# A change to a kernel

A Trainium2 kernel in raw Bass. Each change is traced through the code before it is run; then its result is given, and at the end why.

## The inputs

From the reference program:

~~~python
kernel_name = 'mk_xattn_seq_d2_seqx_r4_06a0a1'
~~~

The reference program's inputs, by name, type and shape:

~~~text
x: float32 [8, 100, 512]
ctx_2048: float32 [8, 361, 512]
mask_BxS2_bf1: bool [8, 361]
L0_xattn_ln1_scale: float32 [512]
L0_xattn_ln1_offset: float32 [512]
L0_xattn_wq1: float32 [512, 2048]
L0_xattn_bq1: float32 [2048]
L0_xattn_wk1: float32 [512, 2048]
L0_xattn_bk1: float32 [2048]
L0_xattn_wv1: float32 [512, 2048]
L0_xattn_bv1: float32 [2048]
L0_xattn_wo1: float32 [2048, 512]
L0_xattn_bo1: float32 [512]
L0_xattn_bias_k1: float32 [1, 1, 16, 128]
L0_xattn_bias_v1: float32 [1, 1, 16, 128]
L0_xattn_ln2_scale: float32 [512]
L0_xattn_ln2_offset: float32 [512]
L0_xattn_wq2: float32 [512, 2048]
L0_xattn_bq2: float32 [2048]
L0_xattn_wk2: float32 [512, 2048]
L0_xattn_bk2: float32 [2048]
L0_xattn_wv2: float32 [512, 2048]
L0_xattn_bv2: float32 [2048]
L0_xattn_wo2: float32 [2048, 512]
L0_xattn_bo2: float32 [512]
L0_xattn_bias_k2: float32 [1, 1, 16, 128]
L0_xattn_bias_v2: float32 [1, 1, 16, 128]
L0_xattn_ln_mlp_scale: float32 [512]
L0_xattn_ln_mlp_offset: float32 [512]
L0_xattn_w_fc1: float32 [512, 2048]
L0_xattn_b_fc1: float32 [2048]
L0_xattn_w_fc2: float32 [2048, 512]
L0_xattn_b_fc2: float32 [512]
L1_xattn_ln1_w: float32 [512]
L1_xattn_ln1_b: float32 [512]
L1_xattn_q_w: float32 [512, 512]
L1_xattn_q_b: float32 [512]
L1_xattn_k_w: float32 [512, 512]
L1_xattn_k_b: float32 [512]
L1_xattn_v_w: float32 [512, 512]
L1_xattn_v_b: float32 [512]
L1_xattn_cproj_w: float32 [512, 512]
L1_xattn_cproj_b: float32 [512]
L1_xattn_ln2_w: float32 [512]
L1_xattn_ln2_b: float32 [512]
L1_xattn_fc_w: float32 [512, 2048]
L1_xattn_fc_b: float32 [2048]
L1_xattn_proj_w: float32 [2048, 512]
L1_xattn_proj_b: float32 [512]
~~~

## The kernel

This version passes the check below. Parts that the changes do not touch are left out, as marked.

~~~python
from contextlib import ExitStack
import concourse.bass as bass
from concourse import mybir
ALU = mybir.AluOpType
ACT = mybir.ActivationFunctionType
F32 = mybir.dt.float32
F32R = mybir.dt.float32r
U8 = mybir.dt.uint8
P = 128
BATCH, LQ, LK, D = 8, 100, 361, 512
NB = BATCH // 2
ROWS = NB * LQ
LT = LK + 1
DC = D // P
TC = 3
TK = [P, P, LT - 2 * P]
HEADS0 = 16
INNER = HEADS0 * P
HG = 4
GROUPS = HEADS0 // HG
UNITS = NB * HG
HD1 = 32
RING = 8
STAGE = 4
MLP_F = 8
MLP_STEPS = INNER // P // MLP_F
SCALE0 = float(P) ** -0.5
SCALE1 = float(HD1) ** -0.5
# ... lines 29 to 35 stand in the diff
ATT0_BASE = [0, GROUPS * len(ATT0_TILES)]
MLP_BASE = [2 * GROUPS * len(ATT0_TILES), HALF_TILES - MLP_STEPS * len(MLP_TILES)]
# ... lines 38 to 58 left out
    return at
def build(nc, T, out):
# ... lines 61 to 74 stand in the diff
        def sem(name):
            return ctx.enter_context(nc.semaphore(name))
        big = sb("big", [P, 2 * ROWS * DC], F32)
        scratch = big[:, 0:DC * ROWS]
        xT = big[:, DC * ROWS:].rearrange("p (c n) -> p c n", c=DC)
        raw_ctx = big[:, 0:2 * NAT].rearrange("p (b t d) -> p b t d", b=2, t=TC)
        centred = scratch.rearrange("p (c n) -> p c n", c=DC)
        p0_all = scratch.rearrange("p (b n) -> p b n", b=NB)
        xio = scratch[:, 0:2 * D].rearrange("p (s d) -> p s d", s=2)
        mask01 = scratch[:, 0:2 * LT].rearrange("p (b n) -> p b n", b=2)
        mask_off = scratch[:, 2 * LT:4 * LT].rearrange("p (b n) -> p b n", b=2)
# ... lines 86 to 89 left out
        ctxT = sb("ctxT", [P, 2, 2, TRA], F32R)
        ctxN = sb("ctxN", [P, 2, NAT], F32R)
        kT = sb("kT", [P, 2, 2, LT], F32R)
        PW = TC * P
        prob = sb("prob", [P, 3, PW], F32)
        pT = sb("pT", [P, 2, 2, TC * ROWS], F32R)
        U = sb("U", [P, 2, DC * HG * ROWS], F32R)
        part = sb("part", [P, 2, 2, ROWS], F32R)
        tmp = sb("tmp", [P, 2, ROWS], F32)
        p0_row = sb("p0_row", [1, ROWS], F32)
        mask_u8 = sb("mask_u8", [P, 2, LK], U8)
        cols = sb("cols", [P, ncol_tiles * P], F32)
# ... lines 102 to 110 stand in the diff
        bank = [ctx.enter_context(nc.psum_tensor(f"bank{i}", [P, 512], F32)) for i in range(8)]
        class S:
            pass
        S.cols_in = sem("cols_in")
        S.cols_cleared = sem("cols_cleared")
        S.ident_cleared = sem("ident_cleared")
        S.ident_ready = sem("ident_ready")
        S.cols_mm = sem("cols_mm")
        S.cols_ready = sem("cols_ready")
        S.prob_cleared = sem("prob_cleared")
        S.mean_ready = sem("mean_ready")
        S.extra_a = sem("extra_a")
        S.extra_ready = sem("extra_ready")
        S.raw_cleared = sem("raw_cleared")
        S.c_mm = sem("c_mm")
        S.c_hi = sem("c_hi")
        S.c_lo = sem("c_lo")
# ... lines 128 to 134 stand in the diff
        S.out_copied = sem("out_copied")
# ... lines 136 to 146 stand in the diff
        S.q_lo = sem("q_lo")
        S.k_mm = sem("k_mm")
        S.k_hi = sem("k_hi")
        S.k_lo = sem("k_lo")
        S.k_col = sem("k_col")
        S.s_mm = sem("s_mm")
        S.nm_ready = sem("nm_ready")
        S.exp_ready = sem("exp_ready")
        S.rden_ready = sem("rden_ready")
        S.p_ready = sem("p_ready")
        S.t_mm = sem("t_mm")
        S.pt_hi = sem("pt_hi")
        S.pt_lo = sem("pt_lo")
        S.u_mm = sem("u_mm")
        S.u_hi = sem("u_hi")
        S.u_lo = sem("u_lo")
        S.v_tmp = sem("v_tmp")
        S.v_hi = sem("v_hi")
        S.v_lo = sem("v_lo")
        S.x_add = sem("x_add")
        S.p0_add = sem("p0_add")
        S.p0_ready = sem("p0_ready")
        S.m_gelu = sem("m_gelu")
        S.m_hi = sem("m_hi")
        S.m_lo = sem("m_lo")
        S.m_add = sem("m_add")
        S.mask_a = sem("mask_a")
        S.mask_ready = sem("mask_ready")
        S.qz_ready = sem("qz_ready")
        S.q1_hi = sem("q1_hi")
        S.q1_lo = sem("q1_lo")
        S.k1_mm = sem("k1_mm")
        S.k1_hi = sem("k1_hi")
        S.k1_lo = sem("k1_lo")
        S.v1_mm = sem("v1_mm")
# ... lines 182 to 188 stand in the diff
        S.p1_ready = sem("p1_ready")
        S.t1_mm = sem("t1_mm")
        S.pt1_hi = sem("pt1_hi")
        S.pt1_lo = sem("pt1_lo")
        S.a_mm = sem("a_mm")
        S.a_hi = sem("a_hi")
        S.a_lo = sem("a_lo")
        S.c_add = sem("c_add")
        S.p1_cleared = sem("p1_cleared")
        S.w_in = [sem(f"w_in{k}") for k in range(STAGE)]
# ... lines 199 to 204 stand in the diff
        START = 1
        def split_mms(eng, dst, parts_l, parts_r, first, last):
            order = [(0, 0), (0, 1), (1, 0)]
            for n, (a, b) in enumerate(order):
                mm = eng.matmul(dst, parts_l[a], parts_r[b], start=first and n == 0,
                                stop=last and n == len(order) - 1)
# ... lines 211 to 216 stand in the diff
            return [ring[:, k % RING, p_, :] for p_ in range(2)]
        def w_cols(k, c):
            return [w[:, c * P:(c + 1) * P] for w in w_slot(k)]
        def ctxT_c(buf, c, t0=0, t1=LT):
# ... lines 221 to 231 left out
        T0 = {t: k for k, t in enumerate(ATT0_TILES)}
# ... lines 233 to 235 left out
        U1 = NB * HEADS0
        def ready(n, k):
            return n + (STAGE + k + 1)
        def done(n, k):
            return START + n + (RING + k + 1)
        L0 = [{k: T[f"L0_xattn_{k}{n}"] for k in ("wq", "wk", "wv", "wo")} for n in (1, 2)]
        mlp = [(T["L0_xattn_w_fc1"], T["L0_xattn_w_fc2"], "L0_xattn_b_fc1", ACT.Gelu),
               (T["L1_xattn_fc_w"], T["L1_xattn_proj_w"], "L1_xattn_fc_b", ACT.Gelu_apprx_tanh)]
        L1W = {"q": T["L1_xattn_q_w"], "k": T["L1_xattn_k_w"], "v": T["L1_xattn_v_w"], "c": T["L1_xattn_cproj_w"]}
        def column_tile(w, n):
# ... lines 246 to 267 stand in the diff
            for t, group in enumerate(COLUMNS):
# ... lines 269 to 288 left out
            def load_tile(n, k, src):
# ... lines 290 to 292 left out
                dst = stage[:, k % STAGE, :]
                if src.shape[1] == DC:
                    dst = dst.rearrange("p (c n) -> p c n", c=DC)
                else:
# ... lines 297 to 311 stand in the diff
                    it, n = att0_step(half, layer, g)
# ... lines 313 to 322 left out
                    sp.wait_ge(S.cols_ready, 1)
                    sp.wait_ge(S.w_done, reached)
                    load_ctxT(half, 1, 1)
                    load_tiles(range(0, RING))
# ... lines 327 to 344 stand in the diff
                    _, n = mlp_step(half, m, st)
                    for k, (kind, f) in enumerate(MLP_TILES):
                        load_tile(n, k, (column_tile(wa, st * MLP_F + f) if kind == "a"
                                         else row_tile(wb, st * MLP_F + f)))
            sp.wait_ge(S.c_out[0], START + 32 * (BATCH // 2))
# ... lines 350 to 401 left out
        def _(pool):
# ... lines 403 to 443 left out
            with pool.Fori(0, 2) as half:
# ... lines 445 to 448 left out
                pool.wait_ge(S.cols_ready, 1)
                pool.wait_ge(S.x_add, reached)
                for p_ in range(2):
                    nc.gpsimd.memset(f32(q_masked[:, p_, :]), 0.0).then_inc(S.qz_ready, 1)
# ... lines 453 to 463 stand in the diff
                    pool.wait_ge(S.cols_ready, 1)
                    pool.wait_ge(S.mask_in[b % 2], reached)
                    nc.gpsimd.tensor_scalar(mask01[0:LQ, b % 2, 1:LT], mask_u8[0:LQ, b % 2, :], 1.0, 1.0,
                                            ALU.mult, ALU.mult).then_inc(S.mask_a, 1)
# ... lines 468 to 482 left out
        def _(pe):
# ... lines 484 to 514 left out
            def x_out(half):
                pe.wait_ge(S.m_add, START + (half + 1) * (2 * MLP_STEPS * DC))
                for b in range(NB):
                    if b >= 2:
                        pe.wait_ge(S.out_copied, START + half * NB + b - 1)
                    for c in range(DC):
                        mm = pe.transpose(bank[6 + b % 2][0:LQ, c * P:(c + 1) * P],
                                          xT[:, c, b * LQ:(b + 1) * LQ], ident[:])
# ... lines 523 to 540 stand in the diff
                    B = it * UNITS
                    for h in range(HG):
                        pe.wait_ge(S.w_ready, ready(n, T0["q", h]))
# ... lines 544 to 549 stand in the diff
                    def keys(u):
                        b, h = divmod(u, HG)
# ... lines 552 to 558 stand in the diff
                            pe.wait_ge(S.k_lo, B + u - 1)
                        for c in range(DC):
                            mm = split_mms(pe, bank[u % 2][:, 0:LT], w_cols(T0["k", h], c),
                                           ctxT_c(b % 2, c), c == 0, c == DC - 1)
                        mm.then_inc(S.w_done if b == NB - 1 else S.k_mm, 1)
# ... lines 564 to 576 left out
                    def transpose_p(u):
                        pe.wait_ge(S.p_ready, B + u + 1)
                        if u >= 2:
                            pe.wait_ge(S.pt_lo, B + u - 1)
                        for t in range(TC):
# ... lines 582 to 613 stand in the diff
                        mm.then_inc(S.w_done, 1)
                    def project(h):
                        pe.wait_ge(S.w_ready, ready(n, T0["o", h]))
# ... lines 617 to 622 left out
                        mm.then_inc(S.w_done, 1)
                    for s in STEPS0:
                        if s < UNITS:
                            keys(s)
                        if 1 <= s <= UNITS:
# ... lines 628 to 636 stand in the diff
            def mlp_block(half, m):
                with pe.Fori(0, MLP_STEPS) as st:
                    M, n = mlp_step(half, m, st)
# ... lines 640 to 645 stand in the diff
                    def down(f):
                        pe.wait_ge(S.m_hi, M * MLP_F + f + 1)
                        pe.wait_ge(S.m_lo, M * MLP_F + f + 1)
                        if f == 0:
                            pe.wait_ge(S.m_add, START + M * DC)
# ... lines 651 to 658 left out
            def attention1(half):
                n = half * HALF_TILES + ATT1_BASE
                for j in range(4):
                    pe.wait_ge(S.w_ready, ready(n, T1["q", j]))
# ... lines 663 to 668 stand in the diff
                def values(b):
# ... lines 670 to 676 stand in the diff
                        if t == 2:
                            pe.wait_ge(S.v1_lo, half * (NB * TC) + b * TC + 1)
                        last_use = b == NB - 1 and t == TC - 1
                        for c in range(DC):
                            mm = split_mms(pe, bank[6 + t % 2][0:TK[t], :], ctxT_c(b % 2, c, t * P, t * P + TK[t]),
# ... lines 682 to 686 left out
                def keys(s):
# ... lines 688 to 694 left out
                    for c in range(DC):
                        mm = split_mms(pe, bank[s % 2][:, 0:LT], w_cols(T1["k", j], c), ctxT_c(b % 2, c),
                                       c == 0, c == DC - 1)
                    mm.then_inc(S.w_done if b == NB - 1 else S.k1_mm, 1)
                def logits(u):
                    s, i = divmod(u, HG)
# ... lines 701 to 707 stand in the diff
                def transpose_p(u):
                    pe.wait_ge(S.p1_ready, half * U1 + u + 1)
                    pe.wait_ge(S.pt1_lo, START + half * U1 + max(u - 1, 0))
                    for t in range(TC):
                        mm = pe.transpose(bank[4 + u % 2][:, t * LQ:(t + 1) * LQ],
                                          prob[0:LQ, u % 3, t * P:(t + 1) * P], ident[0:LQ, 0:LQ])
                    mm.then_inc(S.t1_mm, 1)
                def apply_p(s):
                    b, j = divmod(s, 4)
                    vb = v1[b % 2]
                    pe.wait_ge(S.pt1_hi, half * U1 + (s + 1) * HG)
                    pe.wait_ge(S.pt1_lo, START + half * U1 + (s + 1) * HG)
                    seen = min((s + 2) // 4 + 1, NB) * TC
                    pe.wait_ge(S.v1_hi, half * (NB * TC) + seen)
                    pe.wait_ge(S.v1_lo, half * (NB * TC) + seen)
                    pe.wait_ge(S.a_lo, START + half * (G1 * HG) + max(s - 1, 0) * HG)
                    for t in range(TC):
                        K = TK[t]
                        mm = split_mms(pe, bank[6 + s % 2][:, 0:ROWS],
                                       [vb[0:K, p_, t * D + j * P:t * D + (j + 1) * P] for p_ in range(2)],
                                       [pT[0:K, s % 2, p_, t * ROWS:(t + 1) * ROWS] for p_ in range(2)],
                                       t == 0, t == TC - 1)
                    mm.then_inc(S.a_mm, 1)
# ... lines 731 to 767 left out
        def _(act):
            def high(dst, src, bias=0.0):
                return nc.scalar.activation(dst, src, ACT.Identity, bias=bias)
            act.wait_ge(S.cols_ready, 1)
            with act.Fori(0, BATCH // 2) as i:
                for b in range(2):
# ... lines 774 to 780 stand in the diff
                        high(U[:, 0, a:a + LT], bank[b * DC + c][:, 0:LT]).then_inc(S.c_hi, 1)
# ... lines 782 to 806 stand in the diff
                    B = it * UNITS
                    def head_col(name, h):
                        return cols[:, bass.ds(g * HG + (col[f"L0_xattn_{name}{layer + 1}"] + h), 1)]
# ... lines 810 to 826 left out
                    def p_turned(u):
# ... lines 828 to 832 left out
                        high(dst, bank[4 + u % 2][:, 0:TC * LQ].rearrange("p (t n) -> p t n", t=TC))\
                            .then_inc(S.pt_hi, 1)
                    def exponent(u):
                        act.wait_ge(S.nm_ready, B + u + 1)
# ... lines 837 to 849 stand in the diff
                        if s >= 2:
# ... lines 851 to 863 stand in the diff
                with act.Fori(0, MLP_STEPS) as st:
# ... lines 865 to 878 left out
            def attention1(half):
# ... lines 880 to 903 left out
                def p_turned(u):
                    s, i = divmod(u, HG)
                    act.wait_ge(S.t1_mm, START + half * U1 + u + 1)
                    dst = pT[:, s % 2, 0, :].rearrange("p (t n) -> p t n", t=TC)[:, :, i * LQ:(i + 1) * LQ]
# ... lines 908 to 914 stand in the diff
                def applied(s):
                    b, j = divmod(s, 4)
                    act.wait_ge(S.a_mm, half * G1 + s + 1)
                    for i in range(HG):
                        r, a = slice(i * HD1, (i + 1) * HD1), j * ROWS + b * LQ
                        high(attnT[r, 0, a:a + LQ], bank[6 + s % 2][r, i * LQ:(i + 1) * LQ],
                             cols[r, col["L1_xattn_v_b"] + j:col["L1_xattn_v_b"] + j + 1]).then_inc(S.a_hi, 1)
# ... lines 922 to 946 left out
        def _(dve):
            def low(dst, src, bias, hi):
                return nc.vector.scalar_tensor_tensor(out=dst, in0=src, scalar=bias, in1=f32(hi),
                                                      op0=ALU.add, op1=ALU.subtract)
            def rest(dst, src, hi):
# ... lines 952 to 960 stand in the diff
            dve.wait_ge(S.cols_ready, 1)
            for layer in range(2):
# ... lines 963 to 969 stand in the diff
                                        cols[:, bv:bv + HEADS0], ALU.subtract).then_inc(S.extra_ready, 1)
            dve.wait_ge(S.extra_ready, 4)
            dve.wait_ge(S.prob_cleared, 1)
            with dve.Fori(0, BATCH // 2) as i:
# ... lines 974 to 980 stand in the diff
                        a = o + NAT + c * LT
                        rest(U[:, 1, a:a + LT], bank[b * DC + c][:, 0:LT], U[:, 0, a:a + LT]).then_inc(S.c_lo, 1)
# ... lines 983 to 988 left out
            def x_out(half):
                for b in range(NB):
# ... lines 991 to 993 left out
                    nc.vector.tensor_copy(xio[0:LQ, b % 2, :], bank[6 + b % 2][0:LQ, :]).then_inc(S.out_copied, 1)
            def add_to_x(added):
                for c in range(DC):
                    nc.vector.tensor_tensor(xT[:, c, :], xT[:, c, :], bank[2 + c][:, 0:ROWS], ALU.add)\
# ... lines 998 to 1031 stand in the diff
                reached = dve.to_reg((li + 1) * DC)
                dve.wait_ge(S.cols_ready, 1)
                dve.wait_ge(S.ln_bias, reached)
            def attention0(half, layer):
                with dve.Fori(0, GROUPS) as g:
# ... lines 1037 to 1066 left out
                    def p_turned(u):
                        b, h = divmod(u, HG)
                        dve.wait_ge(S.pt_hi, B + u + 1)
                        hi, lo = (pT[:, b % 2, p_, :].rearrange("p (t n) -> p t n", t=TC)[:, :, h * LQ:(h + 1) * LQ]
# ... lines 1071 to 1084 stand in the diff
                        if 1 <= s <= UNITS:
                            maximum(s - 1)
                        if s >= 2:
# ... lines 1088 to 1096 stand in the diff
                            dve.wait_ge(S.p0_ready, START + (it + 1) * NB)
                        if h >= 2:
# ... lines 1099 to 1126 left out
            def attention1(half):
# ... lines 1128 to 1142 left out
                def keys(s):
                    b, j = divmod(s, 4)
                    dve.wait_ge(S.k1_hi, half * G1 + s + 1)
                    low(kT[:, s % 2, 1, :], bank[s % 2][:, 0:LT],
                        cols[:, col["L1_xattn_k_b"] + j:col["L1_xattn_k_b"] + j + 1], kT[:, s % 2, 0, :])\
# ... lines 1148 to 1166 stand in the diff
                    nc.vector.reciprocal(r, d).then_inc(S.rden1_ready, 1)
                    dve.wait_ge(S.rden1_ready, half * U1 + u + 1)
                    x = prob[0:LQ, u % 3, 1:LT]
                    nc.vector.tensor_scalar(x, x, r, None, ALU.mult).then_inc(S.p1_ready, 1)
# ... lines 1171 to 1177 left out
                def applied(s):
                    b, j = divmod(s, 4)
                    for i in range(HG):
                        r, a = slice(i * HD1, (i + 1) * HD1), j * ROWS + b * LQ
                        dve.wait_ge(S.a_hi, half * (G1 * HG) + s * HG + i + 1)
                        low(attnT[r, 1, a:a + LQ], bank[6 + s % 2][r, i * LQ:(i + 1) * LQ],
                            cols[r, col["L1_xattn_v_b"] + j:col["L1_xattn_v_b"] + j + 1], attnT[r, 0, a:a + LQ])\
                            .then_inc(S.a_lo, 1)
# ... lines 1186 to 1241 left out
~~~

## The check

Each version is built for the chip and then run in the instruction-level simulator with its race detector on. The run must end, and the outputs must be finite and agree with the reference within bounds. A version can fail by a data race, a semaphore race, a deadlock, NaN or inf, wrong values, a read of memory that it has not written, or a refusal by the build. The simulator fills memory that was never written with NaN and refuses most reads of bytes that still belong to an earlier tile.

## Change 1, to the kernel above

~~~diff
--- before.py
+++ after.py
@@ -29,7 +29,7 @@
 EPS = 1e-5
 FMAX = 3.4028234663852886e38
 ATT0_TILES = ([("q", h) for h in range(HG)] + [("k", h) for h in range(HG)]
-              + [("v", 0), ("v", 1), ("o", 0), ("v", 2), ("o", 1), ("v", 3), ("o", 2), ("o", 3)])
+              + [("v", 0), ("v", 1), ("v", 2), ("o", 0), ("v", 3), ("o", 1), ("o", 2), ("o", 3)])
 MLP_TILES = [("a", 0)] + [t for f in range(1, MLP_F) for t in (("a", f), ("b", f - 1))] + [("b", MLP_F - 1)]
 ATT1_TILES = [(m, j) for m in "qvkc" for j in range(4)]
 HALF_TILES = 2 * GROUPS * len(ATT0_TILES) + 2 * MLP_STEPS * len(MLP_TILES) + len(ATT1_TILES)
@@ -61,14 +61,14 @@
     col = column_table()
     ncol_tiles = len(COLUMNS)
     col_dmas = sum(len(g) for g in COLUMNS)
-    norms = [("L0_xattn_ln1_scale", "L0_xattn_ln1_offset", "L0_xattn_bo1"),
-             ("L0_xattn_ln2_scale", "L0_xattn_ln2_offset", "L0_xattn_bo2"),
-             ("L0_xattn_ln_mlp_scale", "L0_xattn_ln_mlp_offset", "L0_xattn_b_fc2"),
-             ("L1_xattn_ln1_w", "L1_xattn_ln1_b", "L1_xattn_cproj_b"),
-             ("L1_xattn_ln2_w", "L1_xattn_ln2_b", "L1_xattn_proj_b")]
+    norms = [("L0_xattn_ln1_scale", "L0_xattn_ln1_offset", "L0_xattn_bo1", ACT.Exp),
+             ("L0_xattn_ln2_scale", "L0_xattn_ln2_offset", "L0_xattn_bo2", ACT.Exp),
+             ("L0_xattn_ln_mlp_scale", "L0_xattn_ln_mlp_offset", "L0_xattn_b_fc2", ACT.Gelu),
+             ("L1_xattn_ln1_w", "L1_xattn_ln1_b", "L1_xattn_cproj_b", ACT.Exp),
+             ("L1_xattn_ln2_w", "L1_xattn_ln2_b", "L1_xattn_proj_b", ACT.Gelu_apprx_tanh)]
     NORMS = len(norms)
     NAT, TRA = TC * D, DC * LT
-    ctx_dram = nc.dram_tensor("ctx_parts", [BATCH, 2, P, NAT + TRA], F32, kind="Internal").ap()
+    ctx_dram = nc.dram_tensor("ctx_parts", [BATCH, P, 2, NAT + TRA], F32, kind="Internal").ap()
     with ExitStack() as ctx:
         def sb(name, shape, dt):
             return ctx.enter_context(nc.sbuf_tensor(name, shape, dt))
@@ -102,9 +102,9 @@
         extra_k = sb("extra_k", [P, 2, HEADS0, 2], F32R)
         extra_v = sb("extra_v", [P, 2, HEADS0], F32)
         ident = sb("ident", [P, P], F32)
-        mean_w = sb("mean_w", [P, P], F32R)
+        mean_w = sb("mean_w", [P, P], F32)
         stat = sb("stat", [P, 16], F32)
-        nmax, denom, rden, eps = stat[:, 0:3], stat[:, 3:6], stat[:, 6:9], stat[:, 9:10]
+        nmax, denom, rden, eps, table_load = stat[:, 0:3], stat[:, 3:6], stat[:, 6:9], stat[:, 9:10], stat[:, 10:12]
         q_masked = U
         attnT = qT
         v1 = [ctxN, hT]
@@ -128,7 +128,6 @@
         S.w_hi = sem("w_hi")
         S.w_ready = sem("w_ready")
         S.w_done = sem("w_done")
-        S.ctxN_in = sem("ctxN_in")
         S.x_mm = sem("x_mm")
         S.x_ready = sem("x_ready")
         S.out_mm = sem("out_mm")
@@ -136,11 +135,11 @@
         S.ln_hi = sem("ln_hi")
         S.ln_lo = sem("ln_lo")
         S.ln_mm = sem("ln_mm")
+        S.ln_var = sem("ln_var")
         S.ln_cent = sem("ln_cent")
         S.ln_sq = sem("ln_sq")
         S.ln_std = sem("ln_std")
         S.ln_rstd = sem("ln_rstd")
-        S.ln_norm = sem("ln_norm")
         S.ln_y = sem("ln_y")
         S.ln_bias = sem("ln_bias")
         S.q_hi = sem("q_hi")
@@ -182,7 +181,6 @@
         S.v1_hi = sem("v1_hi")
         S.v1_lo = sem("v1_lo")
         S.s1_mm = sem("s1_mm")
-        S.s1_masked = sem("s1_masked")
         S.nm1_ready = sem("nm1_ready")
         S.exp1_ready = sem("exp1_ready")
         S.rden1_ready = sem("rden1_ready")
@@ -199,6 +197,7 @@
         S.raw_in = [sem(f"raw_in{b}") for b in range(2)]
         S.c_out = [sem(f"c_out{b}") for b in range(2)]
         S.ctxT_in = [sem(f"ctxT_in{b}") for b in range(2)]
+        S.ctxN_in = [sem(f"ctxN_in{c}") for c in range(DC)]
         S.x_in = [sem(f"x_in{b}") for b in range(2)]
         S.out_saved = [sem(f"out_saved{b}") for b in range(2)]
         S.mask_in = [sem(f"mask_in{b}") for b in range(2)]
@@ -211,6 +210,8 @@
             return mm
         def f32(ap):
             return ap.bitcast(F32)
+        def by_chunk(natural):
+            return natural.rearrange("p (c t k) -> p t c k", c=DC, t=TC)
         def hT_c(part_, c):
             return hT[:, part_, c * ROWS:(c + 1) * ROWS]
         def w_slot(k):
@@ -246,22 +247,23 @@
             return w.rearrange("(c p) n -> p c n", p=P)[:, :, bass.ds(n * P, P)]
         def row_tile(w, n):
             return w.rearrange("(r p) n -> p r n", p=P)[:, bass.ds(n, 1), :]
-        def x_complete(l, half):
+        def x_complete(l, half, c):
             if l == 0:
                 return S.x_ready, half * NB + NB
             if l in (1, 2):
-                return S.x_add, START + (half * 2 + l) * (GROUPS * DC)
+                return S.x_add, START + (half * 2 + l) * (GROUPS * DC) - DC + c + 1
             if l == 3:
-                return S.m_add, START + (half * 2 + 1) * (MLP_STEPS * DC)
-            return S.c_add, half * DC + DC
+                return S.m_add, START + (half * 2 + 1) * (MLP_STEPS * DC) - DC + c + 1
+            return S.c_add, half * DC + c + 1
         STEPS0 = range(UNITS + 2)
-        def apply_at(s):
-            return (s - 6) // HG if s >= 6 and (s - 6) % HG == 0 else None
+        APPLY = {(b + 1) * HG + 2: [(b, c) for c in range(DC)] for b in range(NB - 2)}
+        APPLY[UNITS] = [(NB - 2, 0), (NB - 2, 1)]
+        APPLY[UNITS + 1] = [(NB - 2, 2), (NB - 2, 3)] + [(NB - 1, c) for c in range(DC)]
         block = ctx.enter_context(nc.Block())
         @block.sync
         def _(sp):
             for semaphore in (S.c_hi, S.c_lo, *S.c_out, S.x_mm, S.x_add, S.k_mm, S.u_mm, S.v_tmp, S.p0_ready, S.t_mm,
-                              S.m_gelu, S.m_add, *S.out_saved, S.out_copied, S.mask_ready, S.s1_masked, S.pt1_lo,
+                              S.m_gelu, S.m_add, *S.out_saved, S.out_copied, S.mask_ready, S.nm1_ready, S.pt1_lo,
                               S.a_lo, S.t1_mm):
                 sp.sem_inc(semaphore, START)
             sp.wait_ge(S.cols_cleared, 1)
@@ -297,15 +299,12 @@
                     dst = dst.rearrange("p (r n) -> p r n", r=1)
                 sp.dma_start(dst, src).then_inc(S.w_in[k % STAGE], 16)
             def load_ctxT(half, b, buf):
-                for p_ in range(2):
-                    sp.dma_start(f32(ctxT[:, buf, p_, :]),
-                                 ctx_dram[bass.ds(half * NB + b, 1), p_, :, NAT:NAT + TRA]
-                                 .rearrange("o p n -> p (o n)")).then_inc(S.ctxT_in[buf], 16)
-            def load_ctxN(half, b):
-                for p_ in range(2):
-                    sp.dma_start(f32(ctxN[:, p_, :]),
-                                 ctx_dram[bass.ds(half * NB + b, 1), p_, :, 0:NAT]
-                                 .rearrange("o p n -> p (o n)")).then_inc(S.ctxN_in, 16)
+                sp.dma_start(f32(ctxT[:, buf]), ctx_dram[bass.ds(half * NB + b, 1), :, :, NAT:NAT + TRA]
+                             .rearrange("o p s n -> p (o s) n")).then_inc(S.ctxT_in[buf], 16)
+            def load_ctxN(half, b, c):
+                sp.dma_start(f32(ctxN[:, :, c * PW:(c + 1) * PW]),
+                             ctx_dram[bass.ds(half * NB + b, 1), :, :, c * PW:(c + 1) * PW]
+                             .rearrange("o p s n -> p (o s) n")).then_inc(S.ctxN_in[c], 16)
             def attention0(half, layer):
                 w = L0[layer]
                 with sp.Fori(0, GROUPS) as g:
@@ -327,18 +326,20 @@
                     reached = sp.to_reg(START + it * (NB * DC))
                     sp.wait_ge(S.cols_ready, 1)
                     sp.wait_ge(S.u_mm, reached)
-                    load_ctxN(half, 0)
+                    for c in range(DC):
+                        load_ctxN(half, 0, c)
                     load_tiles(range(RING, len(ATT0_TILES)))
                     for b in range(1, NB):
-                        if b >= 2:
-                            reached = sp.to_reg(START + it * ((NB - 1) * HG) + (b - 1) * HG)
+                        if b + 1 < NB:
+                            reached = sp.to_reg(START + it * ((NB - 1) * HG) + b * HG)
                             sp.wait_ge(S.cols_ready, 1)
                             sp.wait_ge(S.k_mm, reached)
-                            load_ctxT(half, b, b % 2)
-                        reached = sp.to_reg(START + it * (NB * DC) + b * DC)
-                        sp.wait_ge(S.cols_ready, 1)
-                        sp.wait_ge(S.u_mm, reached)
-                        load_ctxN(half, b)
+                            load_ctxT(half, b + 1, (b + 1) % 2)
+                        for c in range(DC):
+                            reached = sp.to_reg(START + it * (NB * DC) + (b - 1) * DC + c + 1)
+                            sp.wait_ge(S.cols_ready, 1)
+                            sp.wait_ge(S.u_mm, reached)
+                            load_ctxN(half, b, c)
             def mlp_loads(half, m):
                 wa, wb = mlp[m][:2]
                 with sp.Fori(0, MLP_STEPS) as st:
@@ -453,11 +454,11 @@
                 n = half * HALF_TILES + ATT1_BASE
                 for k in range(8):
                     split_tile(n, k)
-                pool.wait_ge(S.ln_hi, (half * NORMS + 4) * (3 * DC))
-                pool.wait_ge(S.ln_lo, (half * NORMS + 4) * (3 * DC))
+                pool.wait_ge(S.ln_hi, (half * NORMS + 4) * DC)
+                pool.wait_ge(S.ln_lo, (half * NORMS + 4) * DC)
                 def convert_mask(b):
                     if b >= 2:
-                        reached = pool.to_reg(half * U1 + (b - 1) * HEADS0)
+                        reached = pool.to_reg(START + half * U1 + (b - 1) * HEADS0)
                         pool.wait_ge(S.cols_ready, 1)
                         pool.wait_ge(S.nm1_ready, reached)
                     reached = pool.to_reg(half * 32 + (b // 2 + 1) * 16)
@@ -523,18 +524,17 @@
                     mm.then_inc(S.out_mm, 1)
             def layer_norm(half, l):
                 li = half * NORMS + l
-                for q in range(2):
-                    for c in range(DC):
-                        pe.wait_ge(S.ln_hi, li * (3 * DC) + q * DC + c + 1)
-                        pe.wait_ge(S.ln_lo, li * (3 * DC) + q * DC + c + 1)
-                        for p_ in range(2):
-                            mm = pe.matmul(bank[q][:, 0:ROWS], mean_w[:], hT_c(p_, c),
-                                           start=(c == 0 and p_ == 0), stop=(c == DC - 1 and p_ == 1))
-                    mm.then_inc(S.ln_mm, 1)
-                reached = pe.to_reg(li * (3 * DC) + 3 * DC)
-                pe.wait_ge(S.cols_ready, 1)
-                pe.wait_ge(S.ln_hi, reached)
-                pe.wait_ge(S.ln_lo, li * (3 * DC) + 3 * DC)
+                for c in range(DC):
+                    pe.wait_ge(*x_complete(l, half, c))
+                    mm = pe.matmul(bank[0][:, 0:ROWS], mean_w[:], xT[:, c, :], start=c == 0, stop=c == DC - 1)
+                mm.then_inc(S.ln_mm, 1)
+                for c in range(DC):
+                    pe.wait_ge(S.ln_sq, li * DC + c + 1)
+                    pe.matmul(bank[1][:, 0:ROWS], mean_w[:], tmp[:, c % 2, :], start=c == 0, stop=c == DC - 1)\
+                      .then_inc(S.ln_var, 1)
+            def norm_ready(half, l, c):
+                pe.wait_ge(S.ln_hi, (half * NORMS + l) * DC + c + 1)
+                pe.wait_ge(S.ln_lo, (half * NORMS + l) * DC + c + 1)
             def attention0(half, layer):
                 with pe.Fori(0, GROUPS) as g:
                     it, n = att0_step(half, layer, g)
@@ -544,6 +544,8 @@
                         if h >= 2:
                             pe.wait_ge(S.q_lo, it * HG + h - 1)
                         for c in range(DC):
+                            if h == 0:
+                                norm_ready(half, layer, c)
                             mm = split_mms(pe, bank[h % 2][:, 0:ROWS], w_cols(T0["q", h], c),
                                            [hT_c(0, c), hT_c(1, c)], c == 0, c == DC - 1)
                         mm.then_inc(S.w_done, 1)
@@ -552,7 +554,7 @@
                         if b == 0:
                             pe.wait_ge(S.w_ready, ready(n, T0["k", h]))
                         if h == 0:
-                            pe.wait_ge(S.ctxT_in[b % 2], half * (18 * 32) + (layer * 8 + b // 2 + 1) * 32 + g * 64)
+                            pe.wait_ge(S.ctxT_in[b % 2], half * (18 * 16) + (layer * 8 + b // 2 + 1) * 16 + g * 32)
                         if u < 2:
                             pe.wait_ge(S.q_lo, it * HG + 3 + u)
                         else:
@@ -582,32 +584,31 @@
                             mm = pe.transpose(bank[4 + u % 2][:, t * LQ:(t + 1) * LQ],
                                               prob[0:LQ, u % 3, t * P:(t + 1) * P], ident[0:LQ, 0:LQ])
                         mm.then_inc(S.t_mm, 1)
-                    def apply_p(b):
-                        pe.wait_ge(S.pt_hi, B + (b + 1) * HG)
-                        pe.wait_ge(S.pt_lo, B + (b + 1) * HG)
-                        pe.wait_ge(S.ctxN_in, half * (32 * 32) + (layer * 16 + b + 1) * 32 + g * (NB * 32))
-                        for c in range(DC):
-                            m = b * DC + c
-                            if m < 2:
-                                pe.wait_ge(S.v_tmp, START + it * HG)
-                            else:
-                                pe.wait_ge(S.u_lo, it * (NB * DC) + m - 1)
-                            for t in range(TC):
-                                K = TK[t]
-                                mm = split_mms(
-                                    pe, bank[6 + c % 2][:, 0:ROWS],
-                                    [ctxN[0:K, p_, t * D + c * P:t * D + (c + 1) * P] for p_ in range(2)],
-                                    [pT[0:K, b % 2, p_, t * ROWS:(t + 1) * ROWS] for p_ in range(2)],
-                                    t == 0, t == TC - 1)
-                            mm.then_inc(S.u_mm, 1)
+                    def apply_p(b, c):
+                        if c == 0:
+                            pe.wait_ge(S.pt_hi, B + (b + 1) * HG)
+                            pe.wait_ge(S.pt_lo, B + (b + 1) * HG)
+                        pe.wait_ge(S.ctxN_in[c], half * (32 * 16) + (layer * 16 + b + 1) * 16 + g * (NB * 16))
+                        m = b * DC + c
+                        if m < 2:
+                            pe.wait_ge(S.v_tmp, START + it * HG)
+                        else:
+                            pe.wait_ge(S.u_lo, it * (NB * DC) + m - 1)
+                        for t in range(TC):
+                            K = TK[t]
+                            mm = split_mms(pe, bank[6 + c % 2][:, 0:ROWS],
+                                           [ctxN[0:K, p_, (c * TC + t) * P:(c * TC + t + 1) * P] for p_ in range(2)],
+                                           [pT[0:K, b % 2, p_, t * ROWS:(t + 1) * ROWS] for p_ in range(2)],
+                                           t == 0, t == TC - 1)
+                        mm.then_inc(S.u_mm, 1)
                     def values(h):
                         pe.wait_ge(S.w_ready, ready(n, T0["v", h]))
-                        if h == 0:
-                            pe.wait_ge(S.u_hi, (it + 1) * (NB * DC))
-                            pe.wait_ge(S.u_lo, (it + 1) * (NB * DC))
                         if h >= 2:
                             pe.wait_ge(S.v_tmp, START + it * HG + h - 1)
                         for c in range(DC):
+                            if h == 0:
+                                pe.wait_ge(S.u_hi, it * (NB * DC) + (NB - 1) * DC + c + 1)
+                                pe.wait_ge(S.u_lo, it * (NB * DC) + (NB - 1) * DC + c + 1)
                             a = (c * HG + h) * ROWS
                             mm = split_mms(pe, bank[6 + h % 2][:, 0:ROWS], w_cols(T0["v", h], c),
                                            [U[:, p_, a:a + ROWS] for p_ in range(2)], c == 0, c == DC - 1)
@@ -628,9 +629,8 @@
                             logits(s - 1)
                         if s >= 2:
                             transpose_p(s - 2)
-                        if apply_at(s) is not None:
-                            apply_p(apply_at(s))
-                    apply_p(NB - 1)
+                        for b, c in APPLY.get(s, []):
+                            apply_p(b, c)
                     for k in range(RING, len(ATT0_TILES)):
                         m, h = ATT0_TILES[k]
                         (values if m == "v" else project)(h)
@@ -640,6 +640,8 @@
                     def up(f):
                         pe.wait_ge(S.m_gelu, START + M * MLP_F + max(f - 1, 0))
                         for c in range(DC):
+                            if f == 0:
+                                norm_ready(half, 2 * m + 2, c)
                             mm = split_mms(pe, bank[f % 2][:, 0:ROWS], w_cols(TM["a", f], c),
                                            [hT_c(0, c), hT_c(1, c)], c == 0, c == DC - 1)
                         return mm
@@ -663,6 +665,8 @@
                     if j >= 2:
                         pe.wait_ge(S.q1_lo, half * 16 + (j - 1) * HG)
                     for c in range(DC):
+                        if j == 0:
+                            norm_ready(half, 3, c)
                         mm = split_mms(pe, bank[j % 2][:, 0:ROWS], w_cols(T1["q", j], c),
                                        [hT_c(0, c), hT_c(1, c)], c == 0, c == DC - 1)
                     mm.then_inc(S.w_done, 1)
@@ -670,7 +674,7 @@
                     if b == 0:
                         for j in range(4):
                             pe.wait_ge(S.w_ready, ready(n, T1["v", j]))
-                    pe.wait_ge(S.ctxT_in[b % 2], half * (18 * 32) + (17 + b // 2) * 32)
+                    pe.wait_ge(S.ctxT_in[b % 2], half * (18 * 16) + (17 + b // 2) * 16)
                     if b:
                         pe.wait_ge(S.a_lo, START + half * (G1 * HG) + (4 * b - 2) * HG)
                     for t in range(TC):
@@ -701,7 +705,7 @@
                     b, j = divmod(s, 4)
                     pe.wait_ge(S.k1_hi, half * G1 + s + 1)
                     pe.wait_ge(S.k1_lo, half * G1 + s + 1)
-                    pe.wait_ge(S.s1_masked, START + half * U1 + max(u - 1, 0))
+                    pe.wait_ge(S.nm1_ready, START + half * U1 + max(u - 1, 0))
                     a = (j * HG + i) * ROWS + b * LQ
                     split_mms(pe, bank[2 + u % 2][0:LQ, 0:LT], [q_masked[:, p_, a:a + LQ] for p_ in range(2)],
                               [kT[:, s % 2, p_, :] for p_ in range(2)], True, True).then_inc(S.s1_mm, 1)
@@ -774,7 +778,8 @@
                     o = b * (U.shape[2] // 2)
                     act.wait_ge(S.raw_in[b], i * (16 * TC) + 16 * TC)
                     act.wait_ge(S.c_out[b], START + i * 32)
-                    high(U[:, 0, o:o + NAT], raw_ctx[:, b].rearrange("p t d -> p (t d)")).then_inc(S.c_hi, 1)
+                    high(by_chunk(U[:, 0, o:o + NAT]), raw_ctx[:, b].rearrange("p t (c k) -> p t c k", c=DC))\
+                        .then_inc(S.c_hi, 1)
                     for c in range(DC):
                         act.wait_ge(S.c_mm, i * (2 * DC) + b * DC + c + 1)
                         a = o + NAT + c * LT
@@ -782,25 +787,24 @@
                     act.wait_ge(S.c_hi, START + i * (2 * (1 + DC)) + (b + 1) * (1 + DC))
                     act.wait_ge(S.c_lo, START + i * (2 * (1 + DC)) + (b + 1) * (1 + DC))
                     for p_ in range(2):
-                        act.dma_start(ctx_dram[bass.ds(i * 2 + b, 1), p_].rearrange("o p n -> p (o n)"),
+                        act.dma_start(ctx_dram[bass.ds(i * 2 + b, 1), :, p_].rearrange("o p n -> p (o n)"),
                                       f32(U[:, p_, o:o + NAT + TRA])).then_inc(S.c_out[b], 16)
             def layer_norm(half, l):
                 li = half * NORMS + l
-                act.wait_ge(*x_complete(l, half))
-                for c in range(DC):
-                    high(hT_c(0, c), xT[:, c, :]).then_inc(S.ln_hi, 1)
+                offset, then = norms[l][1], norms[l][3]
+                nc.scalar.activation(table_load[:, 0:1], eps, ACT.Sqrt)
                 for c in range(DC):
                     act.wait_ge(S.ln_cent, li * DC + c + 1)
                     if c >= 2:
-                        act.wait_ge(S.ln_lo, li * (3 * DC) + DC + c - 1)
+                        act.wait_ge(S.ln_var, li * DC + c - 1)
                     nc.scalar.activation(tmp[:, c % 2, :], centred[:, c, :], ACT.Square).then_inc(S.ln_sq, 1)
-                    act.wait_ge(S.ln_sq, li * DC + c + 1)
-                    high(hT_c(0, c), tmp[:, c % 2, :]).then_inc(S.ln_hi, 1)
-                act.wait_ge(S.ln_mm, li * 2 + 2)
+                act.wait_ge(S.ln_var, (li + 1) * DC)
                 nc.scalar.activation(tmp[:, 0, :], bank[1][:, 0:ROWS], ACT.Sqrt, bias=eps).then_inc(S.ln_std, 1)
+                nc.scalar.activation(table_load[:, 1:2], eps, then)
                 for c in range(DC):
                     act.wait_ge(S.ln_y, li * DC + c + 1)
-                    high(hT_c(0, c), centred[:, c, :]).then_inc(S.ln_hi, 1)
+                    high(hT_c(0, c), centred[:, c, :], cols[:, col[offset] + c:col[offset] + c + 1])\
+                        .then_inc(S.ln_hi, 1)
             def attention0(half, layer):
                 with act.Fori(0, GROUPS) as g:
                     it, n = att0_step(half, layer, g)
@@ -837,13 +841,12 @@
                         x = prob[0:LQ, u % 3, 0:LT]
                         nc.scalar.activation(x, x, ACT.Exp, scale=-1.0, bias=nmax[0:LQ, u % 3:u % 3 + 1],
                                              accum_out=denom[0:LQ, u % 3:u % 3 + 1]).then_inc(S.exp_ready, 1)
-                    def applied(b):
-                        for c in range(DC):
-                            act.wait_ge(S.u_mm, START + it * (NB * DC) + b * DC + c + 1)
-                            dst = U[:, 0, c * HG * ROWS:(c + 1) * HG * ROWS]\
-                                .rearrange("p (h n) -> p h n", h=HG)[:, :, b * LQ:(b + 1) * LQ]
-                            high(dst, bank[6 + c % 2][:, 0:ROWS].rearrange("p (h n) -> p h n", h=HG))\
-                                .then_inc(S.u_hi, 1)
+                    def applied(b, c):
+                        act.wait_ge(S.u_mm, START + it * (NB * DC) + b * DC + c + 1)
+                        dst = U[:, 0, c * HG * ROWS:(c + 1) * HG * ROWS]\
+                            .rearrange("p (h n) -> p h n", h=HG)[:, :, b * LQ:(b + 1) * LQ]
+                        high(dst, bank[6 + c % 2][:, 0:ROWS].rearrange("p (h n) -> p h n", h=HG))\
+                            .then_inc(S.u_hi, 1)
                     for s in STEPS0:
                         if s < UNITS:
                             keys(s)
@@ -851,13 +854,14 @@
                             p_turned(s - 2)
                         if 1 <= s <= UNITS:
                             exponent(s - 1)
-                        if apply_at(s) is not None:
-                            applied(apply_at(s))
-                    applied(NB - 1)
+                        for b, c in APPLY.get(s, []):
+                            applied(b, c)
                     for h in range(HG):
                         reached = act.to_reg(START + it * HG + h + 1)
                         act.wait_ge(S.cols_ready, 1)
                         act.wait_ge(S.v_tmp, reached)
+                        if h >= 2:
+                            act.wait_ge(S.w_done, done(n, T0["o", h - 2]))
                         high(part[:, h % 2, 0, :], tmp[:, h % 2, :], head_col("bv", h)).then_inc(S.v_hi, 1)
             def mlp_block(half, m):
                 bias, gelu = mlp[m][2:]
@@ -908,7 +912,7 @@
                     high(dst, bank[4 + u % 2][:, 0:TC * LQ].rearrange("p (t n) -> p t n", t=TC))\
                         .then_inc(S.pt1_hi, 1)
                 def exponent(u):
-                    act.wait_ge(S.nm1_ready, half * U1 + u + 1)
+                    act.wait_ge(S.nm1_ready, START + half * U1 + u + 1)
                     x = prob[0:LQ, u % 3, 1:LT]
                     nc.scalar.activation(x, x, ACT.Exp, scale=-1.0, bias=nmax[0:LQ, u % 3:u % 3 + 1],
                                          accum_out=denom[0:LQ, u % 3:u % 3 + 1]).then_inc(S.exp1_ready, 1)
@@ -952,9 +956,7 @@
                 return nc.vector.tensor_tensor(dst, src, f32(hi), ALU.subtract)
             nc.vector.memset(big[:], 0.0).then_inc(S.raw_cleared, 1)
             nc.vector.memset(eps, EPS).then_inc(S.extra_a, 1)
-            nc.vector.memset(tmp[:, 0, 0:P], 1.0 / D).then_inc(S.extra_a, 1)
-            dve.wait_ge(S.extra_a, 2)
-            nc.vector.tensor_copy(mean_w[:], tmp[:, 0, 0:P]).then_inc(S.mean_ready, 1)
+            nc.vector.memset(mean_w[:], 1.0 / D).then_inc(S.mean_ready, 1)
             dve.wait_ge(S.cols_mm, ncol_tiles)
             nc.vector.tensor_copy(cols[:], bank[0][:, 0:ncol_tiles * P]).then_inc(S.cols_ready, 1)
             nc.vector.memset(prob[:], 0.0).then_inc(S.prob_cleared, 1)
@@ -963,7 +965,7 @@
                 bk = col[f"L0_xattn_bias_k{layer + 1}"]
                 bias_v, bv = col[f"L0_xattn_bias_v{layer + 1}"], col[f"L0_xattn_bv{layer + 1}"]
                 nc.vector.tensor_copy(extra_k[:, layer, :, 0], cols[:, bk:bk + HEADS0]).then_inc(S.extra_a, 1)
-                dve.wait_ge(S.extra_a, 3 + layer)
+                dve.wait_ge(S.extra_a, 2 + layer)
                 nc.vector.tensor_tensor(extra_k[:, layer, :, 1], cols[:, bk:bk + HEADS0],
                                         f32(extra_k[:, layer, :, 0]), ALU.subtract).then_inc(S.extra_ready, 1)
                 nc.vector.tensor_tensor(extra_v[:, layer, :], cols[:, bias_v:bias_v + HEADS0],
@@ -974,7 +976,8 @@
                 for b in range(2):
                     o = b * (U.shape[2] // 2)
                     dve.wait_ge(S.c_hi, START + i * (2 * (1 + DC)) + b * (1 + DC) + 1)
-                    rest(U[:, 1, o:o + NAT], raw_ctx[:, b].rearrange("p t d -> p (t d)"), U[:, 0, o:o + NAT])\
+                    rest(by_chunk(U[:, 1, o:o + NAT]), raw_ctx[:, b].rearrange("p t (c k) -> p t c k", c=DC),
+                         by_chunk(U[:, 0, o:o + NAT]))\
                         .then_inc(S.c_lo, 1)
                     for c in range(DC):
                         dve.wait_ge(S.c_hi, START + i * (2 * (1 + DC)) + b * (1 + DC) + c + 2)
@@ -998,34 +1001,28 @@
                         .then_inc(added, 1)
             def layer_norm(half, l):
                 li = half * NORMS + l
-                scale, offset, bias = norms[l]
-                dve.wait_ge(*x_complete(l, half))
-                for c in range(DC):
-                    dve.wait_ge(S.ln_hi, li * (3 * DC) + c + 1)
-                    rest(hT_c(1, c), xT[:, c, :], hT_c(0, c)).then_inc(S.ln_lo, 1)
-                dve.wait_ge(S.ln_mm, li * 2 + 1)
+                scale, offset, bias = norms[l][:3]
+                dve.wait_ge(S.ln_mm, li + 1)
                 for c in range(DC):
                     nc.vector.tensor_tensor(centred[:, c, :], xT[:, c, :], bank[0][:, 0:ROWS], ALU.subtract)\
                         .then_inc(S.ln_cent, 1)
-                for c in range(DC):
-                    dve.wait_ge(S.ln_hi, li * (3 * DC) + DC + c + 1)
-                    rest(hT_c(1, c), tmp[:, c % 2, :], hT_c(0, c)).then_inc(S.ln_lo, 1)
                 dve.wait_ge(S.ln_std, li + 1)
                 nc.vector.reciprocal(tmp[:, 1, :], tmp[:, 0, :]).then_inc(S.ln_rstd, 1)
+                def scaled(c):
+                    nc.vector.scalar_tensor_tensor(
+                        out=centred[:, c, :], in0=centred[:, c, :], scalar=cols[:, col[scale] + c:col[scale] + c + 1],
+                        in1=tmp[:, 1, :], op0=ALU.mult, op1=ALU.mult).then_inc(S.ln_y, 1)
+                def split(c):
+                    dve.wait_ge(S.ln_hi, li * DC + c + 1)
+                    low(hT_c(1, c), centred[:, c, :], cols[:, col[offset] + c:col[offset] + c + 1], hT_c(0, c))\
+                        .then_inc(S.ln_lo, 1)
                 dve.wait_ge(S.ln_rstd, li + 1)
                 dve.wait_ge(S.ln_cent, (li + 1) * DC)
-                for c in range(DC):
-                    nc.vector.tensor_tensor(centred[:, c, :], centred[:, c, :], tmp[:, 1, :], ALU.mult)\
-                        .then_inc(S.ln_norm, 1)
-                for c in range(DC):
-                    dve.wait_ge(S.ln_norm, li * DC + c + 1)
-                    nc.vector.tensor_scalar(centred[:, c, :], centred[:, c, :],
-                                            cols[:, col[scale] + c:col[scale] + c + 1],
-                                            cols[:, col[offset] + c:col[offset] + c + 1], ALU.mult, ALU.add)\
-                        .then_inc(S.ln_y, 1)
-                for c in range(DC):
-                    dve.wait_ge(S.ln_hi, li * (3 * DC) + 2 * DC + c + 1)
-                    rest(hT_c(1, c), centred[:, c, :], hT_c(0, c)).then_inc(S.ln_lo, 1)
+                scaled(0)
+                for c in range(1, DC):
+                    scaled(c)
+                    split(c - 1)
+                split(DC - 1)
                 for c in range(DC):
                     nc.vector.tensor_scalar(xT[:, c, :], xT[:, c, :], cols[:, col[bias] + c:col[bias] + c + 1], None,
                                             ALU.add).then_inc(S.ln_bias, 1)
@@ -1071,14 +1068,13 @@
                                   for p_ in range(2))
                         rest(lo, bank[4 + u % 2][:, 0:TC * LQ].rearrange("p (t n) -> p t n", t=TC), hi)\
                             .then_inc(S.pt_lo, 1)
-                    def applied(b):
-                        for c in range(DC):
-                            dve.wait_ge(S.u_hi, it * (NB * DC) + b * DC + c + 1)
-                            hi, lo = (U[:, p_, c * HG * ROWS:(c + 1) * HG * ROWS]
-                                      .rearrange("p (h n) -> p h n", h=HG)[:, :, b * LQ:(b + 1) * LQ]
-                                      for p_ in range(2))
-                            rest(lo, bank[6 + c % 2][:, 0:ROWS].rearrange("p (h n) -> p h n", h=HG), hi)\
-                                .then_inc(S.u_lo, 1)
+                    def applied(b, c):
+                        dve.wait_ge(S.u_hi, it * (NB * DC) + b * DC + c + 1)
+                        hi, lo = (U[:, p_, c * HG * ROWS:(c + 1) * HG * ROWS]
+                                  .rearrange("p (h n) -> p h n", h=HG)[:, :, b * LQ:(b + 1) * LQ]
+                                  for p_ in range(2))
+                        rest(lo, bank[6 + c % 2][:, 0:ROWS].rearrange("p (h n) -> p h n", h=HG), hi)\
+                            .then_inc(S.u_lo, 1)
                     for s in STEPS0:
                         if s < UNITS:
                             keys(s)
@@ -1088,9 +1084,8 @@
                             p_turned(s - 2)
                         if 1 <= s <= UNITS:
                             normalise(s - 1)
-                        if apply_at(s) is not None:
-                            applied(apply_at(s))
-                    applied(NB - 1)
+                        for b, c in APPLY.get(s, []):
+                            applied(b, c)
                     def value_sum(h):
                         dve.wait_ge(S.w_done, done(n, T0["v", h]))
                         if h == 0:
@@ -1148,19 +1143,16 @@
                         .then_inc(S.k1_lo, 1)
                 def maximum(u):
                     b = u // HEADS0
-                    x = prob[0:LQ, u % 3, 1:LT]
+                    reached = dve.to_reg(half * U1 + u + 1)
+                    dve.wait_ge(S.cols_ready, 1)
+                    dve.wait_ge(S.s1_mm, reached)
+                    dve.wait_ge(S.t1_mm, START + half * U1 + max(u - 2, 0))
                     if u % HEADS0 == 0:
                         dve.wait_ge(S.mask_ready, START + half * NB + b + 1)
-                    dve.wait_ge(S.s1_mm, half * U1 + u + 1)
-                    dve.wait_ge(S.t1_mm, START + half * U1 + max(u - 2, 0))
-                    nc.vector.tensor_tensor(x, bank[2 + u % 2][0:LQ, 1:LT], mask01[0:LQ, b % 2, 1:LT], ALU.mult)\
-                        .then_inc(S.s1_masked, 1)
-                    reached = dve.to_reg(START + half * U1 + u + 1)
-                    dve.wait_ge(S.cols_ready, 1)
-                    dve.wait_ge(S.s1_masked, reached)
-                    nc.vector.tensor_tensor_reduce(out=x, in0=x, in1=mask_off[0:LQ, b % 2, 1:LT], scale=-SCALE1,
-                                                   scalar=FMAX, op0=ALU.add, op1=ALU.min,
-                                                   accum_out=nmax[0:LQ, u % 3:u % 3 + 1]).then_inc(S.nm1_ready, 1)
+                    nc.vector.tensor_tensor_reduce(out=prob[0:LQ, u % 3, 1:LT], in0=bank[2 + u % 2][0:LQ, 1:LT],
+                                                   in1=mask_off[0:LQ, b % 2, 1:LT], scale=-SCALE1, scalar=FMAX,
+                                                   op0=ALU.add, op1=ALU.min, accum_out=nmax[0:LQ, u % 3:u % 3 + 1])\
+                        .then_inc(S.nm1_ready, 1)
                 def normalise(u):
                     dve.wait_ge(S.exp1_ready, half * U1 + u + 1)
                     d, r = denom[0:LQ, u % 3:u % 3 + 1], rden[0:LQ, u % 3:u % 3 + 1]
~~~

### Trace

1. The hunks, in order.
 - `ATT0_TILES`: `v2` moves ahead of `o0`, and `v3` ahead of `o1`.
 - `norms` gains an activation; `ctx_dram` becomes `[BATCH, P, 2, ...]`.
 - `mean_w` becomes F32; `table_load` takes `stat` columns 10:12.
 - Semaphores: `ln_var` added; `ctxN_in` becomes one per chunk; `ln_norm` and `s1_masked` go; `nm1_ready` gets START.
 - `by_chunk`, per-chunk `x_complete`, and the `APPLY` table are introduced.
 - SP: one DMA per `ctxT` load, four chunk DMAs per `ctxN` load, and `ctxT` loaded one batch earlier.
 - Pool: new LN counts and a new mask wait.
 - PE: layer norm on raw `xT`/`tmp` (banks 0, 1), `norm_ready`, `apply_p(b, c)` (banks 6, 7), and per-chunk waits in `values`.
 - ACT and DVE: new layer norm, `applied(b, c)`, a `w_done` wait before `v_hi`, and masking without `mask01`.

2. Tile order. PE walks `ATT0_TILES`, so `done(n, k)` still counts in issue order. `v2` now precedes `o0`; does `part[:, 0]` get overwritten while `o0` reads it? ACT waits `S.w_done, done(n, T0["o", h - 2])` before `v_hi(2)`, and `v2` itself needs `w_ready` for its tile and `v_tmp` from `value_sum(0)`. The printed lines hold no cycle here; the unseen part of `value_sum` is not judged.

3. Constants. `mean_w` is memset to 1/D directly, with `mean_ready` attached. `extra_a` now counts 1 (eps), 2, 3, and the waits are `2 + layer`, which match. ACT's reads of `eps` follow the `c_lo` waits of the context loop, and those DVE increments come after the `extra_a` wait.

4. Context layout. `by_chunk` puts element (t, c, k) at `c*384 + t*128 + k`; the reader takes `(c*TC+t)*P`, and the chunk DMA takes `c*PW` with PW = 384. These agree. The DVE operands have free dims t, c, k, three in all, which fits the three 3-D patterns the Trainium skill (DVE scalar operands page) gives for `tensor_tensor`. NAT + TRA = 1536 + 1448 = 2984, inside a 3200 half of `U`.

5. `ctxT_in`: 16 loads per buffer in attention0 plus 2 in attention1 gives 18*16 per half, as written. `ctxT` batch b+1 goes to the buffer of batch b-1, and waits `k_mm` at START + it*12 + b*4, which means batches 0..b-1 have been read. `ctxN_in[c]`: 2 layers x 4 groups x 4 batches x 16 = 32*16 per half. Each reload of chunk c waits `u_mm` for that chunk of the previous batch. Closed.

6. Layer norm. Bank 0 receives the mean when `x_complete` allows.
 - For l = 1, 2 the last keys tiles were evacuated before `logits`. For l = 3, `down(7)` waited for `m_hi`.
 - `tmp[:, c % 2]` is rewritten at c = 2 after `ln_var` reaches li*4 + 1, so the c = 0 matmul has finished.
 - `rstd` goes into `tmp[:, 1]` only after `ln_std`, which follows all four `ln_var`.
 - `split(c)` waits `ln_hi` c+1, which follows `ln_y` c+1, so the DVE read of its own scaled chunk is ordered.
 - `hT` is rewritten after `ln_mm`, which comes after all earlier PE reads.
 
 Nothing is open here.

7. Masking. `prob` now takes (logit + `mask_off`) * -scale. With one PSUM input and one SBUF input the operand is legal on VectorE. `bank[2 + u % 2]` is reused after `nm1_ready` START + u - 1, meaning `maximum(u-2)` is done. The Pool count for b >= 2 is START + (b-1)*16, as needed. The size of `mask_off` is in lines left out; whether it absorbs the logit is not decided there.

8. `APPLY`. UNITS = 16, so the entries are s = 6 (batch 0), s = 10 (batch 1), s = 16 (2,0),(2,1), s = 17 (2,2),(2,3),(3,0..3). `pT[0]` is refilled by u = 8, transposed at s = 10 after batch 0 was applied at s = 6. All three engines follow the same table. The `apply_p` wait for m >= 2 is `u_lo` at it*16 + m - 1, so the bank's user m-2 has been evacuated.

9. The end of the group, banks 6 and 7. With it = 0:
 - m = 12 (3,0) uses bank 6; m = 13 uses bank 7.
 - m = 14 (3,2) uses `bank[6 + c % 2]` = bank 6, after `u_lo` >= 13.
 - m = 15 (3,3) uses bank 7, after `u_lo` >= 14.
 - Next on PE, k = 8 is `values(0)`, whose output is `bank[6 + h % 2]` = bank 6.

 Who tells PE that m = 14 has left bank 6? ACT's `applied(3, 2)` read raises `u_hi` to 15, DVE's raises `u_lo` to 15. The removed lines waited `u_hi` and `u_lo` at `(it + 1) * (NB * DC)` = 16 before any matmul.

10. The new wait is inside the loop: at c = 0 it asks for `it * (NB * DC) + (NB - 1) * DC + c + 1` = 13, at c = 1 for 14, at c = 2 for 15, at c = 3 for 16. Values 13 and 14 for `u_lo` were already required by m = 14 and m = 15. So the c = 0 matmuls of `values(0)`, the first with start set, write bank 6 without m = 14 having been read. `w_ready` for tile `v0` depends on tile 0's ring slot, not on this bank, and the `v_tmp` wait applies only from h = 2. No other printed wait stands between them.

11. Timing of that gap: ACT starts its bank 6 read of m = 14 only after PE's `u_mm`, then DVE reads the same bank after `u_hi`. PE meanwhile issues m = 15 and then `values(0)` into the same columns 0:400. The Trainium skill's PSUM page says two engines on one bank and quadrant at once raise a collision, with no arbitration. The sum for (3,2) may also be replaced before DVE subtracts it. The per-chunk wait covers the `U` operand, while the bank is left uncovered. For `values(1)` on bank 7, `values(0)` at c = 3 has already waited for 16, so that bank closes.

12. Weighing. The layout, counts and layer-norm orders close. The `values(0)` write to bank 6 against the ACT and DVE reads of m = 14 is unordered in every group, starting with the first. Wrong values could follow, but the detector would meet the unordered access first. The forecast is a data race on PSUM bank 6.

Verdict before the run: it fails with a data race (chance of passing: 4 in 100).

### Result

The version failed with a data race.

~~~text
PsumBankConflict: PSUM bank conflict (core 0): Activation READ(bank6) and the earlier PE WRITE(bank6) both use PSUM bank 6, partitions 0-31, and nothing orders them: the earlier instruction is PE instruction #609 and engine Activation is only synchronized with PE instructions through #594.
Prior Instruction I-3183 :  PE Matmult out=[dt.float32@bank6_set:[[512, 128], [1, 400]]] in=[dt.float32r@U_set+1600:[[12800, 128], [1, 400]], dt.float32r@ring_set+640:[[8192, 128], [1, 128]]] start_tensor_calc=False stop_tensor_calc=False tile_size=(128, 128) tile_position=(0, 0) 
Current Instruction I-7092 : ACT Activation wait:S[u_mm]>=R[Activation_tmp_7069] out=[dt.float32r@U_set+3500:[[12800, 128], [400, 4], [1, 100]]] in=[dt.float32@bank6_set:[[512, 128], [1, 400]], 0, 1, 0] func=ActivationFunctionType.Identity  update:S[u_hi]++1
~~~

## Why change 1 failed

Another version passed the same check. Against the failing version:

~~~diff
--- before.py
+++ after.py
@@ -606,9 +606,10 @@
                         if h >= 2:
                             pe.wait_ge(S.v_tmp, START + it * HG + h - 1)
                         for c in range(DC):
-                            if h == 0:
-                                pe.wait_ge(S.u_hi, it * (NB * DC) + (NB - 1) * DC + c + 1)
-                                pe.wait_ge(S.u_lo, it * (NB * DC) + (NB - 1) * DC + c + 1)
+                            if h == 0 and c in (0, DC - 1):
+                                chunks = (NB - 1) * DC + (DC - 1 if c == 0 else DC)
+                                pe.wait_ge(S.u_hi, it * (NB * DC) + chunks)
+                                pe.wait_ge(S.u_lo, it * (NB * DC) + chunks)
                             a = (c * HG + h) * ROWS
                             mm = split_mms(pe, bank[6 + h % 2][:, 0:ROWS], w_cols(T0["v", h], c),
                                            [U[:, p_, a:a + ROWS] for p_ in range(2)], c == 0, c == DC - 1)
~~~

The per-chunk waits in `values` cover the operand but not the bank it writes. The last two `apply_p` calls of a group are m = 14 (batch 3, c = 2), in bank 6, and m = 15, in bank 7. `values(0)` then writes `bank[6 + h % 2]`, bank 6. The removed code waited for `u_hi` and `u_lo` at 16 first. The new code asks for 13 at c = 0 and 14 at c = 1, while m = 14 has left bank 6 only at 15.

The message names this pair. The matmul reads `U_set+1600`, which is c = 1, h = 0. ACT writes `U_set+3500` = 2*1600 + 3*100, the evacuation of m = 14. ACT is synchronized through PE #594. Nine matmuls of m = 15, three of c = 0 and three of c = 1 give #609, the last before c = 2 waits for 15.

The deciding rule, that two engines must not touch one PSUM bank and quadrant unordered, is stated by the message and the Trainium skill's PSUM page.

In the repair, c = 0 waits for 15, which frees bank 6 and also covers chunks 1 and 2; c = 3 waits for 16. This cures the fault. A chip would be harmed by a collision when the accesses overlap, or by an overwritten sum when the matmul writes before the sum is read. No chip run is shown.

The trace in hindsight. The forecast was right. Step 10 decided it: `values(0)` asks for 13 at c = 0, a count m = 15 had already passed with 14, so nothing before the matmuls of c = 0 and c = 1 waits for the 15 that frees bank 6. The result confirms step 11's pair, ACT's evacuation of (3,2) against `values(0)`; the reported matmul is one of c = 1, which step 10's count of 14 leaves equally open. Step 2 left the unseen part of `value_sum` unjudged, and step 7 left open whether `mask_off` absorbs the logit, its lines being left out. The other version changes only the `values` wait and passes, so neither doubt is a fault under the check.

To carry over. When one wait before a loop is split into per-chunk waits, list everything the old wait protected: here the operand `U` and also the PSUM bank the first chunk overwrites, whose count can be higher than that chunk's own.
